# A change to a kernel

A Trainium2 kernel in raw Bass. Each change is traced through the code before it is run; then its result is given, and at the end why.

## The inputs

From the reference program:

~~~python
kernel_name = 'mk_vit_tower_postln_d2_tok_img1024_r4_4a0c2b'
~~~

The reference program's inputs, by name, type and shape:

~~~text
x: float32 [128, 3, 96, 96]
L0_tok_pixel_masks: float32 [4, 1, 168, 168]
L0_tok_conv_w: float32 [256, 3, 14, 14]
L0_tok_class_emb: float32 [256]
L0_tok_la_ln_q_g: float32 [256]
L0_tok_la_ln_q_b: float32 [256]
L0_tok_la_wq: float32 [256, 256]
L0_tok_la_ln_kv_g: float32 [256]
L0_tok_la_ln_kv_b: float32 [256]
L0_tok_la_wkv: float32 [256, 512]
L0_tok_la_proj_w: float32 [256, 256]
L0_tok_la_proj_b: float32 [256]
L0_tok_ga_ln_q_g: float32 [256]
L0_tok_ga_ln_q_b: float32 [256]
L0_tok_ga_wq: float32 [256, 256]
L0_tok_ga_ln_kv_g: float32 [256]
L0_tok_ga_ln_kv_b: float32 [256]
L0_tok_ga_wkv: float32 [256, 512]
L0_tok_ga_proj_w: float32 [256, 256]
L0_tok_ga_proj_b: float32 [256]
L0_tok_mod_w: float32 [256, 256]
L0_tok_mod_b: float32 [256]
L0_attn_Wq: float32 [256, 256]
L0_attn_bq: float32 [256]
L0_attn_Wk: float32 [256, 256]
L0_attn_bk: float32 [256]
L0_attn_Wv: float32 [256, 256]
L0_attn_bv: float32 [256]
L0_attn_Wo: float32 [256, 256]
L0_attn_bo: float32 [256]
L0_attn_gamma: float32 [256]
L0_attn_beta: float32 [256]
L0_ffn_router_W: float32 [256, 8]
L0_ffn_router_b: float32 [8]
L0_ffn_ln_g: float32 [8, 256]
L0_ffn_ln_b: float32 [8, 256]
L0_ffn_W1: float32 [8, 256, 1024]
L0_ffn_b1: float32 [8, 1024]
L0_ffn_W2: float32 [8, 1024, 256]
L0_ffn_b2: float32 [8, 256]
L1_attn_Wq: float32 [256, 512]
L1_attn_Wkv: float32 [256, 1024]
L1_attn_Wo: float32 [512, 256]
L1_ffn_Wg: float32 [256, 16]
L1_ffn_bg: float32 [16]
L1_ffn_W1: float32 [16, 256, 1024]
L1_ffn_b1: float32 [16, 1024]
L1_ffn_W2: float32 [16, 1024, 256]
L1_ffn_b2: float32 [16, 256]
~~~

## The kernel

This version passes the check below. Parts that the changes do not touch are left out, as marked.

~~~python
from contextlib import ExitStack
import concourse.bass as bass
from concourse import mybir
ALU = mybir.AluOpType
ACT = mybir.ActivationFunctionType
AX = mybir.AxisListType
F32 = mybir.dt.float32
I32 = mybir.dt.int32
U32 = mybir.dt.uint32
P = 128
STAGE = 99
def reuse(w, p, per):
# ... lines 13 to 17 left out
        self.eng, self.sem, self.n = eng, sem, 0
# ... lines 19 to 24 left out
def build_program(nc, x, conv_w, class_emb, tok_vecs, la_wq, la_wkv, la_proj_w, la_proj_b, ga_wq, ga_wkv,
# ... lines 26 to 29 left out
    C, _, PS, _ = conv_w.shape
    assert B == P and C == 2 * P
    KC = C // P
    CS = 3
    G = IH // PS // CS
    NW = G * G
    NP = CS * CS
    T = NW + 1
# ... lines 38 to 50 left out
    H1 = 8
    INNER = a1_wq.shape[1]
    D1 = INNER // H1
    KI = INNER // P
# ... lines 55 to 58 left out
    assert CAP < SLOT and F0 == f1_w1.shape[2]
# ... lines 60 to 64 left out
    with ctx:
        def sb(name, shape, dt=F32):
            return ctx.enter_context(nc.sbuf_tensor(name, shape, dt))
        def sem(name):
            return ctx.enter_context(nc.semaphore(name))
# ... lines 70 to 73 left out
        def at(off, size, pat=None, /, **kw):
            a = arena[:, off:off + size]
            return a.rearrange(pat, **kw) if pat else a
# ... lines 77 to 100 left out
        assert o <= AR, o
# ... lines 102 to 112 left out
        yln = at(o, T * C, "p (t c) -> p t c", t=T); o += T * C
        assert o <= 16384, o
        w1_1 = [at(i * 4 * KC * F0, 2 * KC * F0, "p (e k f) -> p e k f", e=2, k=KC) for i in range(3)]
        w2_1 = [at(i * 4 * KC * F0 + 2 * KC * F0, 2 * FC * C, "p (e f c) -> p e f c", e=2, f=FC) for i in range(3)]
        w1_0 = [at(16384 + i * 2 * KC * F0, KC * F0, "p (k f) -> p k f", k=KC) for i in range(2)]
# ... lines 118 to 124 stand in the diff
        OT = at(o - 2 * KC * T * P, KI * T * P, "p (k n) -> p k n", k=KI)
        assert KI == 2 * KC
        a1w_s = at(o, KC * 3 * INNER, "p (k n) -> p k n", k=KC); o += KC * 3 * INNER
        a1wo_s = at(o, KI * C, "p (k n) -> p k n", k=KI); o += KI * C
# ... lines 129 to 135 stand in the diff
        xTs = at(o, 3 * KC * P, "p (s k n) -> p s k n", s=3, k=KC); o += 3 * KC * P
        h_sb = at(o, F0); o += F0
        hb = at(o, F0); o += F0
        hTs = at(o, FC * P, "p (f n) -> p f n", f=FC); o += FC * P
        y_sb = at(o, 3 * C, "p (s c) -> p s c", s=3); o += 3 * C
        b2_r = at(o, 3 * C, "p (s c) -> p s c", s=3); o += 3 * C
        yg = at(o, 2 * T * C, "p (k t c) -> p k t c", k=2, t=T); o += 2 * T * C
        assert o <= AR, o
# ... lines 144 to 151 left out
        ident = sb("ident", [P, P])
# ... lines 153 to 158 left out
        stats = sb("stats", [P, NP, 6])
        mv = sb("mv", [P, NP, 2])
# ... lines 161 to 167 left out
        S1 = sb("S1", [P, T, H1, T])
        hs = sb("hs", [P, 3, T * H0])
        ssq = sb("ssq", [P, T, 2 * H1])
        rnorm = sb("rnorm", [P, T, 2 * H1])
# ... lines 172 to 191 left out
        slotu = sb("slotu", [P, 2, T], U32)
        gslotu = sb("gslotu", [P, T], U32)
# ... lines 194 to 196 left out
        gate = sb("gate", [P, 4, T])
        tab = sb("tab", [P, E0, 2 * KC + FC])
        cur = sb("cur", [P, 2, 2 * KC + FC])
        bank = [ctx.enter_context(nc.psum_tensor(f"bank{i}", [P, 512], F32)) for i in range(8)]
        b_top, b_tail, b_conv, b_kvT, b_kv, b_q = bank[0], bank[1], bank[2:4], bank[4], bank[5:7], bank[7]
        b_turn, b_mm = bank[0:2], bank[2:6]
# ... lines 203 to 217 left out
        var_ready = sem("var_ready")
# ... lines 219 to 235 left out
        turned = sem("turned")
        turned_copied = sem("turned_copied")
        product_ready = sem("product_ready")
        product_read = sem("product_read")
        rows_ready = sem("rows_ready")
# ... lines 241 to 243 left out
        gatew_loaded = sem("gatew_loaded")
        scratch_zeroed = sem("scratch_zeroed")
        logits_shifted = sem("logits_shifted")
        attn_exps = sem("attn_exps")
        squares_ready = sem("squares_ready")
# ... lines 249 to 255 stand in the diff
                def s(what):
                    return sem(f"{name}_{what}")
                self.scattered = s("scattered")
                self.scatters = scatters
                self.x_loaded = [s(f"x_loaded{i}") for i in range(slots)]
# ... lines 261 to 268 left out
                self.active = s("active")
                self.down_ready = s("down_ready")
                self.y_ready = s("y_ready")
                self.cur_ready = s("cur_ready")
                self.y_stored = s("y_stored")
# ... lines 274 to 279 stand in the diff
        N_OUT = R0 + 2 + 6 * T
        def tiles(eng, lo, hi, slots, body):
            trips = (hi - 1 - lo) // slots
            with eng.Fori(0, trips) as i:
                for s in range(slots):
# ... lines 285 to 288 left out
        def _(sp):
            sp.dma_start(convw_raw, conv_w.rearrange("(h p) c i j -> p h (c i j)", p=P)).then_inc(convw_loaded, 16)
            def image_rows(wr, pr):
                r = (wr * CS + pr) * PS
                if wr:
                    sp.wait_ge(img_rows[pr], 16 * wr)
                sp.dma_start(img[:, :, r:r + PS, :], x[:, :, r:r + PS, :]).then_inc(img_rows[pr], 16)
            sp.dma_start(cls_r, class_emb.partition_broadcast(P)).then_inc(cls_loaded, 16)
            sp.dma_start(gwq_s, ga_wq.rearrange("(k p) n -> p k n", p=P)).then_inc(cls_loaded, 16)
            for i, v in enumerate(tok_vecs):
# ... lines 299 to 305 left out
            for dst, src in ((wq_s, la_wq), (wkv_s, la_wkv), (proj_s, la_proj_w),
                             (gwkv_s, ga_wkv), (gproj_s, ga_proj_w), (mod_s, mod_w)):
                sp.dma_start(dst, src.rearrange("(k p) n -> p k n", p=P)).then_inc(tokw_loaded, 16)
            image_rows(0, 2)
            for dst, src in ((projb_r, la_proj_b), (gprojb_r, ga_proj_b), (modb_r, mod_b),
# ... lines 311 to 313 left out
                sp.dma_start(dst, src.partition_broadcast(P)).then_inc(rows_loaded, 16)
            for pr in range(CS):
                image_rows(1, pr)
# ... lines 317 to 319 left out
            for dst in (xs0, xs1):
                n = dst.shape[0] // P
                sp.dma_start(dst.rearrange("(n p) c -> p n c", p=P), zeros[:, :].unsqueeze(1).to_broadcast([P, n, C]))\
# ... lines 323 to 328 left out
            sp.dma_start(a1w_s[:, :, 0:INNER], a1_wq.rearrange("(k p) n -> p k n", p=P)).then_inc(a1w_loaded, 16)
            sp.dma_start(a1w_s[:, :, INNER:3 * INNER], a1_wkv.rearrange("(k p) n -> p k n", p=P)).then_inc(a1w_loaded, 16)
            sp.dma_start(a1wo_s, a1_wo.rearrange("(k p) n -> p k n", p=P)).then_inc(a1w_loaded, 16)
            def load_x(ff, j, s, xs):
                sp.wait_ge(ff.x_turned, j + 1)
                sp.dma_start(xrow[:, s, :], xs[bass.ds(j * P, P), :]).then_inc(ff.x_loaded[s], 16)
# ... lines 335 to 340 left out
            def load_biases(ff, j, s, biases):
                sp.wait_ge(ff.y_ready, j + 1)
                for dst, src in biases:
                    sp.dma_start(dst, src).then_inc(ff.w2_loaded[s], 16)
# ... lines 345 to 369 left out
            if STAGE >= 3:
                sp.wait_ge(route_ready, 1)
                with sp.register("tile_expert") as expert:
                    def weights0(j, s):
                        sp.reg_load(expert, eid[0:1, bass.ds(j, 1)])
                        e = sp.snap(expert, min_val=0, max_val=E0 - 1)
                        return (lambda j: load_up(ff0, j, s, w1_0[s], f0_w1[bass.ds(e, 1)].rearrange("e (k p) f -> p (e k) f", p=P)),
                                lambda j: load_down(ff0, j, s, w2_0[s], f0_w2[bass.ds(e, 1)].rearrange("e (f p) c -> p (e f) c", p=P)),
                                lambda j: load_biases(ff0, j, s,
                                                      [(b2_r[:, s, :], f0_b2[bass.ds(e, 1), :].rearrange("e c -> (e c)").partition_broadcast(P))]))
# ... lines 380 to 386 stand in the diff
                            lambda j: load_biases(ff1, j, s,
                                                  [(b2_r[e * SLOT:(e + 1) * SLOT, s, :],
                                                  f1_b2[bass.ds(j * 2 + e, 1), :].rearrange("e c -> (e c)").partition_broadcast(SLOT))
                                                 for e in range(2)]))
                load_tiles(ff1, NPAIR, weights1, xs1, ff1.slots)
                sp.wait_ge(rows_ready, N_OUT)
                sp.dma_start(out, hA).then_inc(out_stored, 16)
                sp.wait_ge(out_stored, 16)
            if STAGE in (2, 3, 4):
                sp.wait_ge(rows_ready, [0, 0, R0 + 2 * T, R0 + 1 + 3 * T, R0 + 1 + 5 * T][STAGE])
                sp.dma_start(out, [0, 0, hB, hA, hB][STAGE]).then_inc(out_stored, 16)
                sp.wait_ge(out_stored, 16)
            if STAGE == 1:
                sp.wait_ge(rows_ready, 10)
                sp.dma_start(out, hA).then_inc(out_stored, 16)
                sp.wait_ge(out_stored, 16)
        @block.gpsimd
        def _(pool):
            step = Steps(pool, pool_step)
            step(pool.memset(ident[:, :], 0.0))
            pool.affine_select(out=ident[:, :], in_=ident[:, :], compare_op=ALU.not_equal, fill=1.0, base=0,
                               pattern=[[-1, P]], channel_multiplier=1).then_inc(consts_made, 1)
            step(pool.memset(upper[:, :], 1.0))
            pool.affine_select(out=upper[:, :], in_=upper[:, :], compare_op=ALU.is_gt, fill=0.0, base=0,
# ... lines 411 to 416 left out
            pool.iota(iota_e[:, :], [[1, E1]], base=0, channel_multiplier=0,
                      allow_small_or_imprecise_dtypes=True).then_inc(consts_made, 1)
            pool.iota(iota_t[:, :], [[1, NT0 + 1]], base=0, channel_multiplier=0,
                      allow_small_or_imprecise_dtypes=True).then_inc(consts_made, 1)
            pool.iota(trash[:, :], [[P, T]], base=E1 * SLOT, channel_multiplier=1,
                      allow_small_or_imprecise_dtypes=True).then_inc(consts_made, 1)
            with pool.Fori(0, G) as wr:
                with pool.Fori(0, G) as wc:
                    w = wr * G + wc
                    for p in range(NP):
                        pr, pc = divmod(p, CS)
                        pool.wait_ge(img_rows[pr], wr * 16 + 16)
                        pool.wait_ge(patch_turned, reuse(w, p, NP))
                        src = img[:, :, bass.ds(wr * (CS * PS) + pr * PS, PS), bass.ds(wc * (CS * PS) + pc * PS, PS)]
                        pool.tensor_copy(packed[:, p % 2, :].rearrange("p (c i j) -> p c i j", c=CH, i=PS), src)\
                            .then_inc(patch_packed, 1)
            def store_tile(ff, ys):
                def store(j, s, i):
                    pool.wait_ge(ff.y_ready, j + 1 + ff.slots)
                    pool.dma_start(ys[bass.ds(j * P, P), :], y_sb[:, s, :]).then_inc(ff.y_stored, 16)
# ... lines 437 to 439 left out
            if STAGE >= 3:
                for ff in (ff0, ff1):
                    pool.sem_inc(ff.y_free, ff.slots)
                pool.wait_ge(route_ready, 1)
                pool.wait_ge(scratch_zeroed, 32)
                for k in range(2):
                    for t in range(T):
# ... lines 447 to 456 stand in the diff
                    pool.indirect_dma_start(xs1, bass.IndirectOffsetOnAxis(ap=slotu[:, 0, t:t + 1], axis=0),
                                            hB[:, t, :], None).then_inc(ff1.scattered, 16)
# ... lines 459 to 465 stand in the diff
            pe.wait_ge(convw_loaded, 16)
            for k in range(NCH):
                kn = P if k < NCH - 1 else KT
                if k >= 2:
                    pe.wait_ge(setup_copied, k - 1)
                for h in range(KC):
                    ins = pe.transpose(bank[k % 2][0:kn, h * P:(h + 1) * P], convw_raw[:, h, k * P:k * P + kn], ident[:, :])
                ins.then_inc(setup_turned, 1)
            pe.wait_ge(vecs_loaded, 16 * N_VEC)
            for k in range(KC):
                ins = pe.transpose(bank[4][:, k * 24:(k + 1) * 24], vec_raw[0:24, k * P:(k + 1) * P], ident[0:24, 0:24])
            ins.then_inc(setup_turned, 1)
            for f in range(FC):
                ins = pe.transpose(bank[5][:, f * 24:(f + 1) * 24], b1_raw[0:24, f * P:(f + 1) * P], ident[0:24, 0:24])
            ins.then_inc(setup_turned, 1)
            pe.wait_ge(redhat_ready, 1)
            for k in range(KC):
                ins = pe.transpose(b_q[:, k * P:(k + 1) * P], redhat[:, k * P:(k + 1) * P], ident[:, :])
# ... lines 484 to 495 left out
            def turn_patch(w, p):
# ... lines 497 to 499 left out
                for k in range(NCH - 1):
                    pe.transpose(b_top[:, k * P:(k + 1) * P], packed[:, p % 2, k * P:(k + 1) * P], ident[:, :])
                pe.transpose(b_tail[0:KT, 0:P], packed[:, p % 2, (NCH - 1) * P:KP], ident[:, :]).then_inc(patch_turned, 1)
# ... lines 503 to 510 left out
            def turn_normed(w, p):
# ... lines 512 to 514 left out
                for k in range(KC):
                    ins = pe.transpose(b_kvT[:, k * P:(k + 1) * P], xhat[:, p, k * P:(k + 1) * P], ident[:, :])
# ... lines 517 to 556 left out
            n_turn, n_mm = [0], [0]
            def turn_rows(src, chunks=KC):
                n = n_turn[0]
                n_turn[0] += 1
                if n >= 2:
                    pe.wait_ge(turned_copied, n - 1)
                for k in range(chunks):
                    ins = pe.transpose(b_turn[n % 2][:, k * P:(k + 1) * P], src[:, k * P:(k + 1) * P], ident[:, :])
                ins.then_inc(turned, 1)
            def project(xt, t, w_s, lo, hi, copied, chunks=KC):
                n = n_mm[0]
                n_mm[0] += 1
                pe.wait_ge(turned_copied, copied)
                if n >= 4:
                    pe.wait_ge(product_read, n - 3)
                for k in range(chunks):
                    ins = pe.matmul(b_mm[n % 4][:, 0:hi - lo], xt[:, k, t * P:(t + 1) * P], w_s[:, k, lo:hi],
                                    start=(k == 0), stop=(k == chunks - 1))
                ins.then_inc(product_ready, 1)
# ... lines 576 to 580 left out
            for n in range(NW):
                pe.wait_ge(rows_ready, n + 1)
# ... lines 583 to 585 left out
            for n in range(NW):
                pe.wait_ge(rows_ready, NW + n + 1)
# ... lines 588 to 591 left out
            pe.wait_ge(product_read, 2 * NW)
# ... lines 593 to 598 left out
            pe.wait_ge(rows_ready, 2 * NW + 1)
# ... lines 600 to 604 left out
            pe.wait_ge(product_read, 3 * NW + 5)
# ... lines 606 to 609 left out
            for t in range(T):
                pe.wait_ge(rows_ready, R0 + t + 1)
# ... lines 612 to 617 left out
            def rank(rhs_own, rhs_all, width, totals=None):
                m = n_mm[0]
                n_mm[0] += 1
                pe.wait_ge(product_read, m - 3)
# ... lines 622 to 628 left out
                ins.then_inc(product_ready, 1)
            def turn_x(ff, j, s, i):
                pe.wait_ge(ff.x_loaded[s], i * 16 + 16)
                pe.wait_ge(ff.xT_ready, j + ff.slots)
                for k in range(KC):
                    ins = pe.transpose(b_x[:, k * P:(k + 1) * P], xrow[:, s, k * P:(k + 1) * P], ident[:, :])
                ins.then_inc(ff.x_turned, 1)
            def turn_h(ff, j):
                pe.wait_ge(ff.h_copied, j + 1 + ff.slots)
                pe.wait_ge(ff.biased, j + ff.slots)
                for f in range(FC):
                    ins = pe.transpose(b_hT[f // 4][:, f % 4 * P:(f % 4 + 1) * P], h_sb[:, f * P:(f + 1) * P], ident[:, :])
# ... lines 641 to 697 left out
            for t in range(T):
                pe.wait_ge(rows_ready, R0 + T + t + 1)
                turn_rows(hB[:, t, :])
            pe.wait_ge(gatew_loaded, 32)
            for t in range(T):
                project(XT2, t, rw_s, 0, E0, n + t + 1)
            n += T
            pe.wait_ge(rows_ready, R0 + 2 * T + 1)
            rank(msum[:, :, 0:E0], mcum[:, :, 0:E0], T * E0, (mcum[:, T - 1, 0:E0], msum[:, T - 1, 0:E0]))
            pe.wait_ge(product_read, n_mm[0])
            pe.wait_ge(turned_copied, n_turn[0])
            expert_tiles(ff0, NT0, up0, down0)
# ... lines 710 to 728 stand in the diff
            for t in range(T):
                pe.wait_ge(rows_ready, R0 + 1 + 4 * T + t + 1)
                turn_rows(hB[:, t, :])
            for t in range(T):
                project(XT, t, wg_s, 0, E1, n + t + 1)
            n += T
            pe.wait_ge(rows_ready, R0 + 1 + 5 * T + 1)
            rank(msum[:, 0, :], None, E1)
            pe.wait_ge(product_read, n_mm[0])
            pe.wait_ge(turned_copied, n_turn[0])
            expert_tiles(ff1, NPAIR, up1, down1)
        @block.scalar
        def _(act):
            step = Steps(act, act_step)
            for k in range(NCH):
                kn = P if k < NCH - 1 else KT
                act.wait_ge(setup_turned, k + 1)
                act.activation(convT[0:kn, k, :], bank[k % 2][0:kn, 0:C], ACT.Copy).then_inc(setup_copied, 1)
            act.wait_ge(setup_turned, NCH + 1)
            act.activation(vecT[:, :, :].rearrange("p k v -> p (k v)"), bank[4][:, 0:KC * 24], ACT.Copy).then_inc(setup_copied, 1)
            act.wait_ge(setup_turned, NCH + 2)
            act.activation(b1T[:, :, :].rearrange("p k v -> p (k v)"), bank[5][:, 0:FC * 24], ACT.Copy).then_inc(setup_copied, 1)
# ... lines 751 to 760 left out
            def std(lo, hi, n):
                act.wait_ge(var_ready, n)
                act.activation(sd[:, lo:hi], mv[:, lo:hi, 1], ACT.Sqrt, bias=eps_sb[:, 0:1]).then_inc(std_ready, 1)
            def affine_turned(dst, src, g, b):
                for k in range(KC):
                    ins = act.activation(dst[:, k, :], src[:, k * P:(k + 1) * P], ACT.Identity,
                                         scale=vec(g, k), bias=vec(b, k))
                return ins
            std(0, 1, 1)
# ... lines 770 to 772 left out
            act.activation(gq_sb[:, :], b_q[:, C:2 * C], ACT.Copy, scale=SCALE).then_inc(q_copied, 1)
            def patch_copied(w, p):
                act.wait_ge(patch_turned, w * NP + p + 1 + CREDIT)
                act.wait_ge(conv_ready, reuse(w, p, NP))
                act.activation(patchT[:, p % 2, 0:NCH - 1, :].rearrange("p k n -> p (k n)"), b_top[:, :], ACT.Copy)
                act.activation(patchT[0:KT, p % 2, NCH - 1, :], b_tail[0:KT, 0:P], ACT.Copy).then_inc(patchT_ready, 1)
            def raw_copied(w, p):
                act.wait_ge(conv_ready, w * NP + p + 1 + CREDIT)
                act.wait_ge(xhat_ready, w * NP + 1)
                act.activation(pe_raw[:, p, :], b_conv[p % 2][:, 0:C], ACT.Copy).then_inc(conv_copied, 1)
# ... lines 783 to 786 left out
            def kv_stored(w, p):
                act.wait_ge(kv_ready, w * NP + p + 1 + CREDIT)
                act.wait_ge(agg_ready, w + 1)
                act.activation(kvw[:, p, :], b_kv[p % 2][:, :], ACT.Copy).then_inc(kv_copied, 1)
# ... lines 791 to 793 left out
            def window(w, first=False, last=False):
# ... lines 795 to 804 left out
                for p in range(NP):
# ... lines 806 to 817 left out
                    if p == 6:
                        act.wait_ge(q_ready, w + 2)
                        act.wait_ge(agg_ready, w + 1)
                        act.activation(q_sb, b_q[:, C:2 * C], ACT.Copy, scale=SCALE).then_inc(q_copied, 1)
# ... lines 822 to 827 left out
            n_turn = [0]
            def rows_turned(dst, t, g=None, b=None, chunks=KC):
                n = n_turn[0]
                n_turn[0] += 1
                act.wait_ge(turned, n + 1)
                d = dst[:, :, t * P:(t + 1) * P]
                if g is None:
                    act.activation(d, b_turn[n % 2][:, 0:chunks * P].rearrange("p (k n) -> p k n", k=chunks), ACT.Copy)\
                        .then_inc(turned_copied, 1)
                else:
                    affine_turned(d, b_turn[n % 2], g, b).then_inc(turned_copied, 1)
            for n in range(NW):
                rows_turned(XT, n)
            for n in range(NW):
                rows_turned(XT2, n)
            std(0, NW, NW * 4 + 2)
            act.wait_ge(product_ready, NW)
            for n in range(NW):
                rows_turned(XT, n, 6, 7)
            act.wait_ge(scores_shifted, NW + 1)
            act.activation(ex[:, 0:NW, :], sc[:, 0:NW, :], ACT.Exp).then_inc(exps_ready, 1)
            act.wait_ge(product_ready, 3 * NW)
            for t in range(NW):
                rows_turned(XT2, t)
            rows_turned(XT, 0)
            rows_turned(XT2, NW)
            act.wait_ge(logits_shifted, 1)
            act.activation(S0[:, :, :, :], S0[:, :, :, :], ACT.Exp, scale=float(D0) ** -0.5).then_inc(attn_exps, 1)
            act.wait_ge(product_ready, 3 * NW + 5)
            for t in range(T):
                rows_turned(XT, t)
            for i in range(2):
                std(0, T, 4 * NW + 3 + i)
            if STAGE < 3:
                return
            act.wait_ge(product_ready, 3 * NW + 1 + 2 * T)
            for t in range(T):
                rows_turned(XT2, t)
            std(0, T, 4 * NW + 5)
            act.wait_ge(logits_shifted, 2)
            act.activation(gate[:, 1, :], gate[:, 0, :], ACT.Exp).then_inc(attn_exps, 1)
            def x_copied(ff, j, s, affine):
# ... lines 870 to 876 left out
                else:
                    ins = act.activation(xTs[:, s, :, :].rearrange("p k n -> p (k n)"), b_x[:, 0:C], ACT.Copy)
                ins.then_inc(ff.xT_ready, 1)
            def h_stored(ff, j):
                act.wait_ge(ff.up_ready, j + 1 + ff.slots)
                act.wait_ge(ff.h_turned, j + ff.slots)
                for n in range(2):
                    ins = act.activation(h_sb[:, n * 512:(n + 1) * 512], b_h[n][:, :], ACT.Copy)
# ... lines 885 to 889 left out
            def expert_tiles(ff, count, affine, func):
# ... lines 891 to 900 left out
                trips = (count - 2) // n
                with act.Fori(0, trips) as i:
                    for s in range(n):
                        body(i * n + s, s)
# ... lines 905 to 936 stand in the diff
            def rstd(lo, hi, n):
                dve.wait_ge(std_ready, n)
                step(dve.reciprocal(rs[:, lo:hi], sd[:, lo:hi]))
            def normed(dst, src, i):
                return dve.tensor_scalar(dst, src, mv[:, i, 0:1], rs[:, i:i + 1], ALU.subtract, ALU.mult)
            dve.wait_ge(cls_loaded, 32)
            dve.wait_ge(consts_made, N_CONST)
            step(dve.bn_stats(stats[:, 0, :], cls_r))
            dve.bn_aggr(mv[:, 0, :], stats[:, 0, :]).then_inc(var_ready, 1)
            rstd(0, 1, 1)
# ... lines 947 to 952 left out
            def finish(lo, w):
                rstd(lo, lo + 3, w * 4 + lo // 3 + 2)
                for p in range(lo, lo + 3):
                    normed(xhat[:, p, :], pe_raw[:, p, :], p).then_inc(xhat_ready, 1)
            WEIGH_STEPS = 4
            def weigh_values(w):
                dve.wait_ge(exps_ready, w + 1)
                step(dve.tensor_reduce(hx[:, 1, :], ex[:, :, :].rearrange("p n h -> p h n"), AX.X, ALU.add))
                step(dve.reciprocal(hx[:, 2, :], hx[:, 1, :]))
                step(dve.tensor_tensor(ex[:, :, :], ex[:, :, :], hx[:, 2, :].unsqueeze(1).to_broadcast([P, NP, H8]), ALU.mult))
                vals = kvw[:, :, C:2 * C]
                step(dve.tensor_tensor(vals.rearrange("p n (h d) -> p n h d", h=H8), vals.rearrange("p n (h d) -> p n h d", h=H8),
                                       ex[:, :, :].unsqueeze(3).to_broadcast([P, NP, H8, DH]), ALU.mult))
            def sum_values(w):
                vals = kvw[:, :, C:2 * C]
                dve.tensor_reduce(agg[:, bass.ds(w, 1), :].rearrange("p a c -> p (a c)"), vals.rearrange("p n c -> p c n"),
                                  AX.X, ALU.add).then_inc(agg_ready, 1)
            def window(w, first=False):
                for p in range(NP):
                    dve.wait_ge(conv_copied, w * NP + p + 1 + CREDIT)
                    ins = dve.bn_stats(stats[:, p, :], pe_raw[:, p, :])
# ... lines 974 to 977 left out
                    if p in (3, 5, 8):
                        batch = {3: 0, 5: 3, 8: 6}[p]
                        for i in range(batch, batch + 3):
                            ins = dve.bn_aggr(mv[:, i, :], stats[:, i, :])
                        ins.then_inc(var_ready, 1)
# ... lines 983 to 986 left out
                step(dve.tensor_reduce(redhat, pe_raw.rearrange("p n c -> p c n"), AX.X, ALU.add))
                finish(6, w)
                step(dve.tensor_scalar(red, redhat, 1.0 / NP, None, ALU.mult))
                dve.wait_ge(rows_loaded, 16 * N_ROWS)
                step(dve.bn_stats(stats[:, 0, :], red))
                dve.tensor_tensor(redb[:, bass.ds(w, 1), :].rearrange("p a c -> p (a c)"), red, projb_r, ALU.add)
                dve.bn_aggr(mv[:, 0, :], stats[:, 0, :]).then_inc(var_ready, 1)
                rstd(0, 1, w * 4 + 5)
                normed(redhat, red, 0).then_inc(redhat_ready, 1)
                dve.wait_ge(q_copied, w + 2)
                for r in range(3):
                    dve.wait_ge(kv_copied, w * NP + 3 * r + 3 + CREDIT)
                    keys = kvw[:, 3 * r:3 * r + 3, 0:C]
                    step(dve.tensor_tensor(keys, keys, q_sb.unsqueeze(1).to_broadcast([P, 3, C]), ALU.mult))
                    step(dve.tensor_reduce(sc[:, 3 * r:3 * r + 3, :],
                                           keys.rearrange("p n (h d) -> p n h d", h=H8), AX.X, ALU.add))
                step(dve.tensor_reduce(hx[:, 0, :], sc[:, :, :].rearrange("p n h -> p h n"), AX.X, ALU.max))
# ... lines 1004 to 1007 left out
            base, per = step.n, step.n - before + WEIGH_STEPS
            with dve.Fori(1, NW) as w:
                step.loop(base, w - 1, per)
# ... lines 1011 to 1014 left out
            n_mm = [0]
            def product():
                n = n_mm[0]
                n_mm[0] += 1
                dve.wait_ge(product_ready, n + 1)
                return b_mm[n % 4]
            for n in range(NW):
                b = product()
                dve.tensor_tensor(local[:, n, :], b[:, 0:C], redb[:, n, :], ALU.add).then_inc(product_read, 1)
                dve.wait_ge(product_read, n + 1)
                dve.bn_stats(stats[:, n, :], local[:, n, :]).then_inc(rows_ready, 1)
            dve.wait_ge(rows_ready, NW)
            for n in range(NW):
                ins = dve.bn_aggr(mv[:, n, :], stats[:, n, :])
            ins.then_inc(var_ready, 1)
            for n in range(NW):
                b = product()
                dve.tensor_tensor(hA[:, n, :], b[:, 0:C], modb_r, ALU.add).then_inc(product_read, 1)
            rstd(0, NW, NW * 4 + 2)
            for n in range(NW):
                normed(lhat[:, n, :], local[:, n, :], n).then_inc(rows_ready, 1)
            for n in range(NW):
                b = product()
                dve.tensor_copy(gkv[:, n, :], b[:, :]).then_inc(product_read, 1)
            dve.wait_ge(product_read, 3 * NW)
# ... lines 1040 to 1051 left out
            dve.tensor_reduce(gagg, gprod.rearrange("p n c -> p c n"), AX.X, ALU.add).then_inc(rows_ready, 1)
            dve.wait_ge(rows_ready, 2 * NW + 1)
            step(dve.tensor_tensor(gprod[:, 0, :], cls_r, gprojb_r, ALU.add))
            def read_product(dst, row_):
                b = product()
                width = dst.free_size()
                if row_ is None:
                    dve.tensor_copy(dst, b[:, 0:width]).then_inc(product_read, 1)
                else:
                    dve.tensor_tensor(dst, b[:, 0:width], row_, ALU.add).then_inc(product_read, 1)
# ... lines 1062 to 1067 left out
            dve.tensor_tensor(hA[:, NW, :], b[:, 0:C], gprod[:, 0, :], ALU.add).then_inc(product_read, 1)
            for t in range(2, T):
                qkv_read(t)
            def spread(a, n, where):
                shape = list(a.shape)
                shape.insert(where, n)
                return a.unsqueeze(where).to_broadcast(shape)
            dve.wait_ge(product_read, n_mm[0])
            for t in range(T):
                pr = prod0[:, 0:(t + 1) * C].rearrange("p (s c) -> p s c", s=t + 1)
# ... lines 1078 to 1082 left out
            dve.tensor_tensor(flat0, flat0, spread(hs[:, 0, :], T, 2), ALU.subtract).then_inc(logits_shifted, 1)
# ... lines 1084 to 1087 left out
            for t in range(T):
                pr = prod0[:, 0:(t + 1) * C].rearrange("p (s h d) -> p s h d", s=t + 1, h=H0)
                step(dve.tensor_tensor(pr, qkv0[:, 0:t + 1, 2 * C:3 * C].rearrange("p s (h d) -> p s h d", h=H0),
                                       spread(S0[:, t, :, 0:t + 1].rearrange("p h s -> p s h"), D0, 3), ALU.mult))
                dve.tensor_reduce(attn0[:, t, :], prod0[:, 0:(t + 1) * C].rearrange("p (s c) -> p c s", s=t + 1),
                                  AX.X, ALU.add).then_inc(rows_ready, 1)
                dve.wait_ge(rows_ready, R0 + t + 1)
            n_std = [NW * 4 + 2]
            def row_stats(src):
                for t in range(T):
                    ins = dve.bn_stats(stats[:, t, :], src[:, t, :])
                step(ins)
                for t in range(T):
                    ins = dve.bn_aggr(mv[:, t, :], stats[:, t, :])
                ins.then_inc(var_ready, 1)
                n_std[0] += 1
                rstd(0, T, n_std[0])
            for t in range(T):
                read_product(yln[:, t, :], bo_r)
            dve.wait_ge(product_read, n_mm[0])
# ... lines 1108 to 1115 left out
            for t in range(T):
                normed(hB[:, t, :], yln[:, t, :], t).then_inc(rows_ready, 1)
            if STAGE < 3:
                return
            dve.wait_ge(rows_ready, R0 + 2 * T)
# ... lines 1121 to 1126 left out
            dve.wait_ge(product_read, n_mm[0])
# ... lines 1128 to 1133 left out
            dve.tensor_tensor(gate[:, 0, :], best[:, :, 1], best[:, :, 0], ALU.subtract).then_inc(logits_shifted, 1)
# ... lines 1135 to 1145 left out
            dve.sem_inc(rows_ready, 1)
# ... lines 1147 to 1149 left out
            dve.tensor_copy(rk[:, :, 0:E0], b[:, 0:T * E0].rearrange("p (t e) -> p t e", t=T)).then_inc(product_read, 1)
# ... lines 1151 to 1153 left out
            step(dve.tensor_tensor_scan(incl[:, :], ones_sb[:, 0:E0], ntile[:, :], 0.0, ALU.mult, ALU.add))
            step(dve.tensor_tensor(basee[:, :], incl[:, :], ntile[:, :], ALU.subtract))
            step(dve.tensor_scalar(basee[:, :], basee[:, :], float(P), None, ALU.mult))
            dve.wait_ge(product_read, n_mm[0])
            step(dve.tensor_tensor(rk[:, :, 0:E0], rk[:, :, 0:E0], spread(basee[:, :], T, 1), ALU.add))
            for k in range(2):
                step(dve.tensor_tensor(oh[:, k, :, 0:E0], oh[:, k, :, 0:E0], rk[:, :, 0:E0], ALU.mult))
                step(dve.tensor_reduce(slotf[:, k, :], oh[:, k, :, 0:E0], AX.X, ALU.add))
            step(dve.tensor_copy(slotu[:, :, :], slotf[:, :, :]))
            step(dve.tensor_tensor(cmp_t[:, :, :], spread(iota_t[:, 0:NT0], E0, 2), spread(incl[0:1, :], NT0, 1), ALU.is_ge))
            step(dve.tensor_reduce(eidf[:, :], cmp_t[:, :, :], AX.X, ALU.add))
# ... lines 1165 to 1172 left out
            step(dve.tensor_scalar(gate[:, 0, :], gate[:, 1, :], 1.0, None, ALU.add))
            step(dve.reciprocal(gate[:, 2, :], gate[:, 0, :]))
            step(dve.tensor_tensor(gate[:, 3, :], gate[:, 1, :], gate[:, 2, :], ALU.mult))
            step(dve.tensor_tensor(gate[:, 0, :], gate[:, 2, :], gate[:, 3, :], ALU.add))
            step(dve.tensor_scalar(gate[:, 0, :], gate[:, 0, :], 1.0, None, ALU.add))
            dve.wait_ge(route_ready, 1)
            def biased0(ff, j, s):
                dve.wait_ge(ff.h_turned, j + 1 + ff.slots)
                dve.wait_ge(ff.active, j + ff.slots)
                for n in range(2):
                    ins = dve.tensor_tensor(hb[:, n * 512:(n + 1) * 512].rearrange("p (f n) -> p f n", f=4),
                                            b_hT[n][:, :].rearrange("p (f n) -> p f n", f=4),
                                            spread(cur[:, s, 2 * KC + 4 * n:2 * KC + 4 * n + 4], P, 2), ALU.add)
                ins.then_inc(ff.biased, 1)
            def biased1(ff, j, s):
                dve.wait_ge(ff.h_turned, j + 1 + ff.slots)
                dve.wait_ge(ff.active, j + ff.slots)
                for n in range(2):
                    bias = b1T[:, 4 * n:4 * n + 4, bass.ds(j * 2 + E0, 2)]
                    ins = dve.tensor_tensor(hb[:, n * 512:(n + 1) * 512].rearrange("p (f e n) -> p f e n", f=4, e=2),
                                            b_hT[n][:, :].rearrange("p (f e n) -> p f e n", f=4, e=2),
                                            spread(bias, SLOT, 3), ALU.add)
# ... lines 1195 to 1217 left out
            with dve.register("tile_expert") as expert:
                def cur_read(j, s):
                    dve.reg_load(expert, eid[0:1, bass.ds(j, 1)])
                    e = dve.snap(expert, min_val=0, max_val=E0 - 1)
                    dve.wait_ge(ff0.xT_ready, j + 1)
# ... lines 1223 to 1257 stand in the diff
            dve.wait_ge(attn_exps, 3)
            flat1 = S1[:, :, :, :].rearrange("p t h s -> p (t h) s")
            hs1 = hs[:, :, 0:T * H1]
            step(dve.tensor_reduce(hs1[:, 0, :], flat1, AX.X, ALU.add))
# ... lines 1262 to 1279 stand in the diff
                return
            for t in range(T):
                read_product(lg[:, t, :], bg_r)
            dve.wait_ge(product_read, n_mm[0])
            step(dve.tensor_reduce(gate[:, 0, :], lg[:, :, :], AX.X, ALU.max))
            dve.tensor_tensor(lg[:, :, :], lg[:, :, :], spread(gate[:, 0, :], E1, 2), ALU.subtract).then_inc(logits_shifted, 1)
# ... lines 1286 to 1293 left out
            step(dve.tensor_tensor(oh[:, 0, :, :], spread(iota_e[:, :], T, 1), spread(bestf[:, :, 0], E1, 2), ALU.is_equal))
            dve.tensor_reduce(msum[:, 0, :], oh[:, 0, :, :].rearrange("p t e -> p e t"), AX.X, ALU.add).then_inc(rows_ready, 1)
            tiles_before(E1)
            step(dve.tensor_reduce(gate[:, 1, :], lg2[:, :, :], AX.X, ALU.add))
            step(dve.reciprocal(gate[:, 2, :], gate[:, 1, :]))
            b = product()
            dve.tensor_tensor(rk[:, :, :], mcum[:, :, :], spread(b[:, 0:E1], T, 1), ALU.add).then_inc(product_read, 1)
            dve.wait_ge(product_read, n_mm[0])
            step(dve.tensor_tensor(oh[:, 0, :, :], oh[:, 0, :, :], rk[:, :, :], ALU.mult))
            step(dve.tensor_reduce(slotf[:, 0, :], oh[:, 0, :, :], AX.X, ALU.add))
            step(dve.tensor_scalar(gate[:, 0, :], slotf[:, 0, :], float(CAP), None, ALU.is_lt))
            step(dve.tensor_scalar(slotf[:, 1, :], slotf[:, 0, :], float(CAP), None, ALU.min))
            step(dve.scalar_tensor_tensor(slotf[:, 1, :], bestf[:, :, 0], float(SLOT), slotf[:, 1, :], ALU.mult, ALU.add))
            step(dve.tensor_copy(gslotu[:, :], slotf[:, 1, :]))
            step(dve.tensor_tensor(slotf[:, 1, :], slotf[:, 1, :], trash[:, :], ALU.subtract))
            step(dve.tensor_tensor(slotf[:, 1, :], slotf[:, 1, :], gate[:, 0, :], ALU.mult))
            step(dve.tensor_tensor(slotf[:, 1, :], slotf[:, 1, :], trash[:, :], ALU.add))
# ... lines 1311 to 1318 stand in the diff
            row_stats(hX)
            for t in range(T):
                ins = normed(hA[:, t, :], hX[:, t, :], t).then_inc(rows_ready, 1)
TOK, A0, FF0, A1, FF1 = "L0_tok_", "L0_attn_", "L0_ffn_", "L1_attn_", "L1_ffn_"
def kernel(**inputs):
# ... lines 1324 to 1335 left out
    B, T, C = inputs["x"].shape[0], 5, inputs[A0 + "Wo"].shape[1]
# ... lines 1337 to 1349 left out
~~~

## The check

Each version is built for the chip and then run in the instruction-level simulator with its race detector on. The run must end, and the outputs must be finite and agree with the reference within bounds. A version can fail by a data race, a semaphore race, a deadlock, NaN or inf, wrong values, a read of memory that it has not written, or a refusal by the build. The simulator fills memory that was never written with NaN and refuses most reads of bytes that still belong to an earlier tile.

## Change 1, to the kernel above

~~~diff
--- before.py
+++ after.py
@@ -118,7 +118,9 @@
         w2_0 = [at(16384 + i * 2 * KC * F0 + KC * F0, FC * C, "p (f c) -> p f c", f=FC) for i in range(2)]
         o = 24576
         hA = at(o, T * C, "p (t c) -> p t c", t=T); o += T * C
-        hB = at(o, T * C, "p (t c) -> p t c", t=T); o += T * C
+        hB = at(o, T * C, "p (t c) -> p t c", t=T)
+        squares = at(o, 2 * INNER); o += T * C
+        assert 2 * INNER <= T * C
         hX = at(o, T * C, "p (t c) -> p t c", t=T); o += T * C
         XT = at(o, KC * T * P, "p (k n) -> p k n", k=KC); o += KC * T * P
         XT2 = at(o, KC * T * P, "p (k n) -> p k n", k=KC); o += KC * T * P
@@ -129,7 +131,8 @@
         assert o <= IMG + 2 * KP + 2 * NCH * P + 2 * NP * C + NP * 2 * C, o
         work = o
         qkv1 = at(o, T * 3 * INNER, "p (t n) -> p t n", t=T); o += T * 3 * INNER
-        prod1 = at(o, T * INNER); o += T * INNER
+        prod1 = at(o, T * INNER, "p (s c) -> p s c", s=T); o += T * INNER
+        weighted = [prod1, qkv1[:, :, 0:INNER], qkv1[:, :, INNER:2 * INNER]]
         assert o <= AR, o
         o = work
         xrow = at(o, 3 * C, "p (s c) -> p s c", s=3); o += 3 * C
@@ -249,7 +252,7 @@
         norms_ready = sem("norms_ready")
         table_ready = sem("table_ready")
         route_ready = sem("route_ready")
-        gathered = sem("gathered")
+        gathered = [sem(f"gathered{t}") for t in range(T)]
         class Ffn:
             def __init__(self, name, slots, scatters):
                 self.slots = slots
@@ -274,6 +277,7 @@
                 self.y_free = s("y_free")
         ff0, ff1 = Ffn("ff0", 2, 2 * T), Ffn("ff1", 3, T)
         block = ctx.enter_context(nc.Block())
+        TURNED_1 = 4 * NW + 2 + 3 * T
         N_VEC, N_TOKW, N_ROWS = 12, 6, 11
         N_CONST = 10
         R0 = 2 * NW + 1
@@ -380,7 +384,8 @@
                     load_tiles(ff0, NT0, weights0, xs0, 1)
             if STAGE >= 5:
                 sp.wait_ge(ff0.y_ready, NT0 + ff0.slots)
-                sp.wait_ge(gathered, 16 * 2 * T)
+                for t in range(T):
+                    sp.wait_ge(gathered[t], 16 * 2)
                 def weights1(j, s):
                     return (lambda j: load_up(ff1, j, s, w1_1[s], f1_w1[bass.ds(j * 2, 2)].rearrange("e (k p) f -> p e k f", p=P)),
                             lambda j: load_down(ff1, j, s, w2_1[s], f1_w2[bass.ds(j * 2, 2)].rearrange("e (f p) c -> p e f c", p=P)),
@@ -447,10 +452,10 @@
                         pool.indirect_dma_start(xs0, bass.IndirectOffsetOnAxis(ap=slotu[:, k, t:t + 1], axis=0),
                                                 hX[:, t, :], None).then_inc(ff0.scattered, 16)
                 tiles(pool, 0, NT0, 2, store_tile(ff0, ys0))
-                for k in range(2):
-                    for t in range(T):
+                for t in range(T):
+                    for k in range(2):
                         pool.indirect_dma_start(yg[:, k, t, :], None, ys0,
-                                                bass.IndirectOffsetOnAxis(ap=slotu[:, k, t:t + 1], axis=0)).then_inc(gathered, 16)
+                                                bass.IndirectOffsetOnAxis(ap=slotu[:, k, t:t + 1], axis=0)).then_inc(gathered[t], 16)
             if STAGE >= 5:
                 pool.wait_ge(route_ready, 2)
                 for t in range(T):
@@ -459,7 +464,7 @@
                 tiles(pool, 0, NPAIR, 3, store_tile(ff1, ys1))
                 for t in range(T):
                     pool.indirect_dma_start(yg[:, 0, t, :], None, ys1,
-                                            bass.IndirectOffsetOnAxis(ap=gslotu[:, t:t + 1], axis=0)).then_inc(gathered, 16)
+                                            bass.IndirectOffsetOnAxis(ap=gslotu[:, t:t + 1], axis=0)).then_inc(gathered[t], 16)
         @block.tensor
         def _(pe):
             pe.wait_ge(consts_made, N_CONST)
@@ -710,19 +715,34 @@
             pe.wait_ge(ff0.y_ready, NT0 + ff0.slots)
             if STAGE < 4:
                 return
-            for t in range(T):
-                pe.wait_ge(rows_ready, R0 + 1 + 2 * T + t + 1)
-                turn_rows(hA[:, t, :])
+            pe.wait_ge(rows_ready, R0 + 1 + 2 * T + 1)
+            turn_rows(hA[:, 0, :])
             pe.wait_ge(a1w_loaded, 48)
             for t in range(T):
-                for i in range(3):
+                if t + 1 < T:
+                    pe.wait_ge(rows_ready, R0 + 1 + 2 * T + t + 2)
+                    turn_rows(hA[:, t + 1, :])
+                for i in range(2):
                     project(XT, t, a1w_s, i * INNER, (i + 1) * INNER, n + t + 1)
+            for t in range(T):
+                project(XT, t, a1w_s, 2 * INNER, 3 * INNER, n + t + 1)
             n += T
+            assert n_turn[0] == TURNED_1
+            def sum_turned(parts):
+                m = n_turn[0]
+                n_turn[0] += 1
+                pe.wait_ge(turned_copied, m - 1)
+                for k in range(KI):
+                    for i, part in enumerate(parts):
+                        ins = pe.matmul(b_turn[m % 2][:, k * P:(k + 1) * P], part[:, k * P:(k + 1) * P], ident[:, :],
+                                        start=(i == 0), stop=(i == len(parts) - 1))
+                ins.then_inc(turned, 1)
             for t in range(T):
                 pe.wait_ge(rows_ready, R0 + 1 + 3 * T + t + 1)
-                turn_rows(qkv1[:, t, 0:INNER], KI)
-            for t in range(T):
-                project(OT, t, a1wo_s, 0, C, n + t + 1, KI)
+                sum_turned([weighted[t % 3][:, i, :] for i in (0, 1, 4)])
+                if t >= 1:
+                    project(OT, t - 1, a1wo_s, 0, C, n + t, KI)
+            project(OT, T - 1, a1wo_s, 0, C, n + T, KI)
             n += T
             if STAGE < 5:
                 return
@@ -905,32 +925,48 @@
                 for j in range(n * trips, count - 1):
                     body(j, j % n, count - j)
             expert_tiles(ff0, NT0, True, ACT.Gelu)
-            std(0, T, 4 * NW + 6)
+            n_std, n_mm = 4 * NW + 6, [3 * NW + 1 + 2 * T + T + T + 1]
+            def product_copied(dst):
+                n = n_mm[0]
+                n_mm[0] += 1
+                act.wait_ge(product_ready, n + 1)
+                act.activation(dst, b_mm[n % 4][:, :], ACT.Copy).then_inc(product_read, 1)
+            std(0, 1, n_std)
+            std(1, 2, n_std + 1)
             if STAGE < 4:
+                for t in range(2, T):
+                    std(t, t + 1, n_std + t)
                 return
-            for t in range(T):
-                rows_turned(XT, t)
-            base = 3 * NW + 1 + 2 * T + T + T + 1
-            act.wait_ge(product_read, base + 3 * T)
-            act.activation(prod1.rearrange("p (t n) -> p t n", t=T), qkv1[:, :, 0:INNER], ACT.Square).then_inc(squares_ready, 1)
-            act.activation(OT.rearrange("p k n -> p (k n)").rearrange("p (t n) -> p t n", t=T), qkv1[:, :, INNER:2 * INNER],
-                           ACT.Square).then_inc(squares_ready, 1)
-            act.wait_ge(norms_ready, 2)
+            rows_turned(XT, 0)
+            for t in range(T):
+                if t + 2 < T:
+                    std(t + 2, t + 3, n_std + t + 2)
+                if t + 1 < T:
+                    rows_turned(XT, t + 1)
+                for i in range(2):
+                    product_copied(qkv1[:, t, i * INNER:(i + 1) * INNER])
+                act.wait_ge(product_read, n_mm[0])
+                if t:
+                    act.wait_ge(norms_ready, t)
+                act.activation(squares, qkv1[:, t, 0:2 * INNER], ACT.Square).then_inc(squares_ready, 1)
+            for t in range(T):
+                product_copied(qkv1[:, t, 2 * INNER:3 * INNER])
+            act.wait_ge(norms_ready, T)
             act.activation(rnorm[:, :, :], ssq[:, :, :], ACT.Sqrt).then_inc(norms_ready, 1)
             act.wait_ge(logits_shifted, 3)
             act.activation(S1[:, :, :, :], S1[:, :, :, :], ACT.Exp, scale=16.0, bias=neg16[:, 0:1]).then_inc(attn_exps, 1)
             for t in range(T):
                 rows_turned(OT, t, chunks=KI)
-            std(0, T, 4 * NW + 7)
+            std(0, T, n_std + T)
             if STAGE < 5:
                 return
-            act.wait_ge(product_ready, base + 4 * T)
+            act.wait_ge(product_ready, n_mm[0] + T)
             for t in range(T):
                 rows_turned(XT, t)
             act.wait_ge(logits_shifted, 4)
             act.activation(lg2[:, :, :], lg[:, :, :], ACT.Exp).then_inc(attn_exps, 1)
             expert_tiles(ff1, NPAIR, False, ACT.Relu)
-            std(0, T, 4 * NW + 8)
+            std(0, T, n_std + T + 1)
         @block.vector
         def _(dve):
             step = Steps(dve, dve_step)
@@ -1223,35 +1259,42 @@
                     dve.wait_ge(ff0.biased, j + 1)
                     dve.tensor_copy(cur[:, s, :].unsqueeze(1), tab[:, bass.ds(e, 1), :]).then_inc(ff0.cur_ready, 1)
                 expert_tiles(ff0, NT0, cur_read, biased0, 2)
-            dve.wait_ge(gathered, 16 * 2 * T)
             for t in range(T):
                 ins = dve.tensor_scalar(hX[:, t, :], hB[:, t, :], gate[:, 0, t:t + 1], None, ALU.mult)
             step(ins)
-            for k in range(2):
-                for t in range(T):
-                    ins = dve.scalar_tensor_tensor(hX[:, t, :], yg[:, k, t, :], gate[:, 2 + k, t:t + 1], hX[:, t, :],
-                                                   ALU.mult, ALU.add)
-                step(ins)
-            row_stats(hX)
-            for t in range(T):
+            def combine(t):
+                dve.wait_ge(gathered[t], 16 * 2)
+                for k in range(2):
+                    step(dve.scalar_tensor_tensor(hX[:, t, :], yg[:, k, t, :], gate[:, 2 + k, t:t + 1], hX[:, t, :],
+                                                  ALU.mult, ALU.add))
+                step(dve.bn_stats(stats[:, t, :], hX[:, t, :]))
+                dve.bn_aggr(mv[:, t, :], stats[:, t, :]).then_inc(var_ready, 1)
+            combine(0)
+            for t in range(T):
+                if t + 1 < T:
+                    combine(t + 1)
+                n_std[0] += 1
+                rstd(t, t + 1, n_std[0])
                 normed(hA[:, t, :], hX[:, t, :], t).then_inc(rows_ready, 1)
             if STAGE < 4:
                 return
-            for t in range(T):
-                for i in range(3):
-                    read_product(qkv1[:, t, i * INNER:(i + 1) * INNER], None)
-            for n, sq in enumerate((prod1, OT.rearrange("p k n -> p (k n)"))):
-                dve.wait_ge(squares_ready, n + 1)
-                dve.tensor_reduce(ssq[:, :, n * H1:(n + 1) * H1], sq.rearrange("p (t h d) -> p t h d", t=T, h=H1),
-                                  AX.X, ALU.add).then_inc(norms_ready, 1)
-            dve.wait_ge(norms_ready, 3)
+            copied = n_mm[0]
+            n_mm[0] += 3 * T
+            def scores(dst, n, a, b_):
+                step(dve.tensor_tensor(prod1[:, 0:n, :], a, b_, ALU.mult))
+                step(dve.tensor_reduce(dst, prod1[:, 0:n, :].rearrange("p s (h d) -> p s h d", h=H1), AX.X, ALU.add))
+            for t in range(T):
+                dve.wait_ge(product_read, copied + 2 * t + 2)
+                scores(S1[:, t, :, 0:t + 1].rearrange("p h s -> p s h"), t + 1,
+                       qkv1[:, 0:t + 1, INNER:2 * INNER], spread(qkv1[:, t, 0:INNER], t + 1, 1))
+                dve.wait_ge(squares_ready, t + 1)
+                dve.tensor_reduce(ssq[:, t, :], squares.rearrange("p (h d) -> p h d", h=2 * H1), AX.X, ALU.add)\
+                    .then_inc(norms_ready, 1)
+                if t:
+                    scores(S1[:, 0:t, :, t], t, qkv1[:, 0:t, 0:INNER], spread(qkv1[:, t, INNER:2 * INNER], t, 1))
+            dve.wait_ge(norms_ready, T + 1)
             step(dve.tensor_scalar(ssq[:, :, :], rnorm[:, :, :], 1e-12, None, ALU.max))
             step(dve.reciprocal(rnorm[:, :, :], ssq[:, :, :]))
-            for t in range(T):
-                pr = prod1[:, 0:T * INNER].rearrange("p (s c) -> p s c", s=T)
-                step(dve.tensor_tensor(pr, qkv1[:, :, INNER:2 * INNER], spread(qkv1[:, t, 0:INNER], T, 1), ALU.mult))
-                step(dve.tensor_reduce(S1[:, t, :, :].rearrange("p h s -> p s h"),
-                                       pr.rearrange("p s (h d) -> p s h d", h=H1), AX.X, ALU.add))
             step(dve.tensor_tensor(S1[:, :, :, :], S1[:, :, :, :], spread(rnorm[:, :, 0:H1], T, 3), ALU.mult))
             dve.tensor_tensor(S1[:, :, :, :], S1[:, :, :, :], spread(rnorm[:, :, H1:].rearrange("p s h -> p h s"), T, 1),
                               ALU.mult).then_inc(logits_shifted, 1)
@@ -1262,18 +1305,29 @@
             step(dve.tensor_scalar(hs1[:, 1, :], hs1[:, 0, :], 1e-6, None, ALU.max))
             step(dve.reciprocal(hs1[:, 2, :], hs1[:, 1, :]))
             step(dve.tensor_tensor(flat1, flat1, spread(hs1[:, 2, :], T, 2), ALU.mult))
-            for t in range(T):
-                pr = prod1[:, 0:T * INNER].rearrange("p (s h d) -> p s h d", s=T, h=H1)
-                step(dve.tensor_tensor(pr, qkv1[:, :, 2 * INNER:].rearrange("p s (h d) -> p s h d", h=H1),
-                                       spread(S1[:, t, :, :].rearrange("p h s -> p s h"), D1, 3), ALU.mult))
-                dve.tensor_reduce(qkv1[:, t, 0:INNER], prod1[:, 0:T * INNER].rearrange("p (s c) -> p c s", s=T),
-                                  AX.X, ALU.add).then_inc(rows_ready, 1)
-                dve.wait_ge(rows_ready, R0 + 1 + 3 * T + t + 1)
-            for t in range(T):
+            dve.wait_ge(product_read, n_mm[0])
+            def attended(t):
                 b = product()
                 dve.tensor_tensor(hX[:, t, :], b[:, 0:C], hA[:, t, :], ALU.add).then_inc(product_read, 1)
-            dve.wait_ge(product_read, n_mm[0])
-            row_stats(hX)
+                dve.wait_ge(product_read, n_mm[0])
+                return dve.bn_stats(stats[:, t, :], hX[:, t, :])
+            for t in range(T):
+                pr = weighted[t % 3]
+                if t >= 3:
+                    dve.wait_ge(turned, TURNED_1 + t - 2)
+                step(dve.tensor_tensor(pr.rearrange("p s (h d) -> p s h d", h=H1),
+                                       qkv1[:, :, 2 * INNER:].rearrange("p s (h d) -> p s h d", h=H1),
+                                       spread(S1[:, t, :, :].rearrange("p h s -> p s h"), D1, 3), ALU.mult))
+                dve.tensor_tensor(pr[:, 0:2, :], pr[:, 0:2, :], pr[:, 2:4, :], ALU.add).then_inc(rows_ready, 1)
+                if t >= 2:
+                    attended(t - 2)
+            attended(T - 2)
+            step(attended(T - 1))
+            for t in range(T):
+                ins = dve.bn_aggr(mv[:, t, :], stats[:, t, :])
+            ins.then_inc(var_ready, 1)
+            n_std[0] += 1
+            rstd(0, T, n_std[0])
             for t in range(T):
                 normed(hB[:, t, :], hX[:, t, :], t).then_inc(rows_ready, 1)
             if STAGE < 5:
@@ -1311,8 +1365,8 @@
             dve.tensor_copy(slotu[:, 0, :], slotf[:, 1, :]).then_inc(route_ready, 1)
             step(dve.tensor_tensor(gate[:, 3, :], gate[:, 0, :], gate[:, 2, :], ALU.mult))
             expert_tiles(ff1, NPAIR, lambda j, s: None, biased1, 3)
-            dve.wait_ge(gathered, 16 * 3 * T)
-            for t in range(T):
+            for t in range(T):
+                dve.wait_ge(gathered[t], 16 * 3)
                 ins = dve.scalar_tensor_tensor(hX[:, t, :], yg[:, 0, t, :], gate[:, 3, t:t + 1], hB[:, t, :],
                                                ALU.mult, ALU.add)
             step(ins)
~~~

### Trace

1. The diff, hunk by hunk.
 - Arena: `squares` (2*INNER) aliases hB.
 - `prod1` becomes 3-D; `weighted` names prod1 and the q and k parts of qkv1.
 - `gathered` becomes T semaphores.
 - `TURNED_1` is a new constant.
 - SP waits on each `gathered[t]`.
 - Pool gathers run t-outer, k-inner.
 - PE: turns of hA are interleaved with the q,k projections, V comes later, and `sum_turned` sums three parts in PSUM banks 0 and 1.
 - ACT: per-row `std`, copies of products out of banks 2-5, per-row squares, `norms_ready` waits.
 - DVE: per-row `combine`, `scores`, `attended`, and waits on `turned`.
 - DVE: final gather waits per row.

2. Sizes. C = 2*P = 256 and KC = 2. KI == 2*KC gives KI = 4 and INNER = 512. `kernel` sets T = 5, so NW = 4 and R0 = 9. `squares` takes 1024 of hB's 1280 columns, so the assert holds. The arena total does not grow.

3. Does `squares` overwrite a live hB? DVE reads hB in `hX = hB * gate` and steps on it before `combine(0)`. ACT's first Square follows products that follow `rows_ready` from `normed(hA[:, 0, :])`. hB is rewritten by `normed(hB...)` after the attention. That order closes the question.

4. hX is now written before any `gathered` wait. The scatter from hX counts in `ff0.scattered`. DVE reaches the write after `expert_tiles(ff0, ...)`, whose tiles depend on the x loads; the line by which SP waits for `scattered` is left out. Nothing printed shows a break.

5. Gather counts. `gathered[t]` gets 2 x 16 = 32 from the first layer and 16 more from the second, so 48 = `16 * 3`. Both DVE waits and the SP wait match, and each is the full total of what has been issued so far, so no partial DMA count satisfies them.

6. `product_read` has two incrementing engines. DVE's earlier increments are all waited for by PE (`pe.wait_ge(product_read, n_mm[0])`) before the tiles. ACT then adds 3*T = 15, and DVE waits for `n_mm[0]`, which includes these, before `attended`. The phases do not mix. ACT's base is 13+10+5+5+1 = 34 = `3 * NW + 1 + 2 * T + T + T + 1`, the same constant the removed wait used.

7. `sum_turned`: `part.T @ ident` gives the transpose, and parts 0, 1, 4 after `pr[:, 0:2] += pr[:, 2:4]` cover all five rows. Four column blocks of 128 fill one bank. `start` on block k clears the has_written bits of the whole bank, but the Trainium skill's PSUM page says only bits are cleared, not data, and each block is finished before the next begins. The values hold. `TURNED_1` = 16+2+15 = 33 matches the PE's count of NW*4 + 2 + T*3, and t = 3 waits for 34, the end of `sum_turned` for t = 0, before reusing prod1.

8. Scores: the pairs (t, 0..t) and (0..t-1, t) together fill all 25 entries of S1 per head. Destination `S1[:, 0:t, :, t]` has shape [t, H1], as does the reduced source. This closes.

9. The ordering of ACT against DVE around `std` and `norms_ready`. ACT's program: `std(0, 1, n_std)`, `std(1, 2, n_std + 1)`, `rows_turned(XT, 0)`, then for each t: `std(t + 2, ...)` if t+2 < 5, `rows_turned(XT, t + 1)`, two copies, `if t: act.wait_ge(norms_ready, t)`, Square. Here n_std = 22, so `std` for row r raises `std_ready` to 22 + r, since the old code's sole `std(0, T, 4 * NW + 6)` was matched by DVE's sixth post-window count.

10. DVE's program: `combine(0)`, then for each t: `combine(t + 1)`, `rstd(t, t + 1, n_std[0])` waiting for `std_ready` 22 + t, `normed(hA[:, t, :])`. The loop containing `.then_inc(norms_ready, 1)` stands wholly after this loop. Question: can ACT pass its first `norms_ready` wait before DVE needs a `std` that ACT has yet to issue?

11. By hand. ACT issues std rows 0 and 1 (`std_ready` 22, 23) once combine(1) is done. DVE t=0 passes at 22, t=1 passes at 23 after combine(2). ACT trip t=0: std row 2 (24), turn of row 1, two copies, no norms wait, Square, `squares_ready` 1. DVE t=2: combine(3), passes at 24. ACT trip t=1: std row 3 (25), turn of row 2, copies 36 and 37, then `act.wait_ge(norms_ready, 1)`.

12. DVE t=3: combine(4), passes at 25, writes hA row 3. DVE t=4: no combine, `rstd(4, 5, 26)` waits for `std_ready` >= 26. That comes from std row 4, which ACT issues at the head of trip t=2, behind its wait on `norms_ready` >= 1.

13. Does anything else raise `norms_ready`? The printed increments are DVE's `tensor_reduce(ssq[:, t, :], ...)` in the scores loop, and ACT's Sqrt after `norms_ready` T. Both lie later. The old code's waits of 2 and 3 after two DVE reductions and one Sqrt show the count starts at 0. ACT's and DVE's streams are in order, so neither wait can be stepped over.

14. So ACT at trip t=1 waits for DVE's first norm, and DVE at t=4 waits for ACT's std of row 4. PE then stalls too, on `rows_ready` for row 4. No timing opens the cycle: std rows 0 to 3 are ahead of the block and row 4 is not.

15. Other places: qkv1 row 4 overlaps yg, but its write depends on combine(4) through hA row 4; it is not reached. Weighing: no race or wrong value was found ahead of this point, and the cycle occurs on every schedule. The forecast is a hang between the scalar and vector engines, with `std_ready` at 25 and `norms_ready` at 0.

Verdict before the run: it deadlocks (chance of passing: 3 in 100).

### Result

The version deadlocked.

~~~text
DeadlockException: Deadlock detected!
simulate(): machine quiescent with 14 timeline(s) still parked — deadlock:
  Core 0: DVE waits for ACT, ACT waits for DVE.
  The program has branches, so an instruction said to be still to come may never run.
  Core 0: DVE is stuck at I-3759 (Reciprocal, kernel.py:975): std_ready (Sem117) is 25 and must be >= 26. ACT I-2810 (Activation, kernel.py:783) would add 1, but comes 1 instruction after I-2808, where ACT is stuck; 2 more instructions would add to it.
  Core 0: ACT is stuck at I-2808 (Ac
~~~

## Trying a fix

Steps 11 to 14 found this cycle. In the message, DVE's Reciprocal is the `rstd` of row 4, wanting `std_ready` 26 while it stands at 25. ACT's line is cut, but its place fits step 11's first `norms_ready` wait. Row 4's `std` must precede that wait.

~~~diff
--- before.py
+++ after.py
@@ -934,12 +934,13 @@
             std(0, 1, n_std)
             std(1, 2, n_std + 1)
+            std(2, 3, n_std + 2)
             if STAGE < 4:
-                for t in range(2, T):
+                for t in range(3, T):
                     std(t, t + 1, n_std + t)
                 return
             rows_turned(XT, 0)
             for t in range(T):
-                if t + 2 < T:
-                    std(t + 2, t + 3, n_std + t + 2)
+                if t + 3 < T:
+                    std(t + 3, t + 4, n_std + t + 3)
                 if t + 1 < T:
                     rows_turned(XT, t + 1)
~~~

Rows 0 to 2 now go ahead of the loop, row 3 in trip 0 and row 4 in trip 1, before the first `norms_ready` wait. Each `std` needs only a `combine` that DVE reaches with earlier rows' `std`, so no new cycle forms. There are still five increments, and the arena is unchanged. The remaining risk is the attention code that the hang hid, mainly the aliases of `weighted` and `squares`; their printed waits close by hand. Chance of passing: 85 in 100.

The patched version passed the check.

The run confirms that `std` of row 4, issued ahead of the first `norms_ready` wait, removes the cycle; the patched version was not run on a chip. It cures the fault and changes no count, but orders more than before: `rows_turned(XT, 0)` now stands behind row 2's `std`, so behind `combine(2)`. Issuing row 4's `std` in trip t=1 just before that wait would, by the code, mend it too (not run).

## Why change 1 failed

The rule comes from the code: on engines that each run one stream in order, a wait can be met only if its increment is not queued behind another wait that can itself be met only after the first has passed. Before the change, a single `std(0, T, 4 * NW + 6)` served all rows ahead of ACT's only `norms_ready` wait, so no row's `std` could be held behind it.

A chip would hang too: the Trainium skill's page on debugging hangs names an unsatisfiable set of semaphore waits as a cause (not run).

The trace in hindsight. Step 12 decided the case and holds, with step 13 closing the escape. Step 9 miscounts in passing: `rstd(0, 1, w * 4 + 5)` ends the windows at 17, so 22 is the fifth count after them, not the sixth; its 22 + r stands. Step 14's PE stall on row 4 fits the code; the printed part of the message does not name PE.

The first run settled the cycle and the value 25; it did not show `norms_ready` at 0, and it reached only part of what steps 3 to 8 cover. The patched version ran on through the scores, the weighing and the second layer and passed, which bears out the results of those steps in the simulator. Step 4 rested on a left-out line, and step 13 on the printed increments of `norms_ready`.

To carry over. When a bulk stage is split into per-row stages across in-order engines, list each engine's waits and increments in issue order, and check that no row's increment is queued behind a wait that can be met only after some engine has waited for that increment.
